# A change to a kernel

A Trainium2 kernel in raw Bass. Each change is traced through the code before it is run; then its result is given, and at the end why.

## The inputs

From the reference program:

~~~python
kernel_name = 'mk_adaln_ffn_d1_seqx_r4_35b4e8'
~~~

The reference program's inputs, by name, type and shape:

~~~text
x: float32 [128, 64, 1024]
cond_128: float32 [128, 128]
L0_cond_W0: float32 [128, 128]
L0_cond_b0: float32 [128]
L0_cond_W1: float32 [128, 128]
L0_cond_b1: float32 [128]
L0_cond_W2: float32 [128, 8]
L0_cond_b2: float32 [8]
L0_cond_weight: float32 [8, 64, 64, 1]
L0_cond_bias_k: float32 [8, 64]
L0_ffn_W_base: float32 [1024, 1024]
L0_ffn_b_base: float32 [1024]
L0_ffn_W_router: float32 [8, 1024]
L0_ffn_A: float32 [8, 16, 1024]
L0_ffn_B: float32 [8, 1024, 16]
~~~

## The kernel

This version passes the check below. Parts that the changes do not touch are left out, as marked.

~~~python
from contextlib import ExitStack
import numpy as np
import concourse.bass as bass
from concourse import mybir
ALU = mybir.AluOpType
ACT = mybir.ActivationFunctionType
F32 = mybir.dt.float32
F32R = mybir.dt.float32r
U32 = mybir.dt.uint32
AX_X = mybir.AxisListType.X
P = 128
BATCH, CH, D = 128, 64, 1024
HID = 128
KERNELS = 8
EXPERTS, RANK = 8, 16
ER = EXPERTS * RANK
PAIR = P // CH
TILES = BATCH // PAIR
UNITS = TILES // 2
BANK = 512
AR = ER + EXPERTS
WIDE = AR + D
HALF = WIDE // 2
PART = HALF // 2
CHUNKS = 4
XBLOCK = CHUNKS * P
WBLOCK = CHUNKS * HALF
CUTS = (0, 384, 772, WIDE)
PIECES = 3
LORA_SCALE = 2.0
ROUTE_STEPS = 9
B11, B21, T1, B22, T2, T4, T3 = range(7)
B12 = T4
PRODUCTS, FIRST_PRODUCTS, FIRST_SPLITS = 7, 8, 4
AT = {"A11": 1, "A12": 2, "S2": 3, "S1": 4, "S3": 5, "S4": 6, "A22": 7}
FIRST_PRODUCT = {("A11", B11): 1, ("A21", B11): 2, ("A12", B21): 3, ("A22", B21): 4, ("A11", B12): 5,
                 ("A21", B12): 6, ("A12", B22): 7, ("A22", B22): 8}
FIRST_SPLIT = {"A11": 1, "A21": 2, "A12": 3, "A22": 4}
FIRST_SLOT = {"A11": 0, "A12": 1, "A21": 2, "A22": 3}
WEIGHT = {"A11": B11, "A12": B21, "S2": T2, "S1": T1, "S3": T3, "S4": B22, "A22": T4}
LAST_AT = {"A11": 1, "A12": 2, "S2": 3, "S1": 4, "S4": 5, "S3": 6, "A22": 7}
SLOT = {"A11": 0, "A12": 1, "S2": 2, "S1": 3, "S3": 0, "S4": 1, "A22": 2}
SLOTS = 4
RAW = {"A11": 0, "A12": 1, "A21": 2, "A22": 3, "S2": 0, "S4": 1, "S3": 2}
SUM_AT = {"S1": 1, "S3": 2, "S2": 3, "S4": 4}
SMALL = {}
# ... lines 47 to 51 left out
SMALL_COLS = _at
KEEP_COLS = P + 2 * EXPERTS
GROUPS, GROUP_ROWS = 4, 32
GROUP_COLS = CH * CH // GROUPS
MIX_COLS = GROUP_COLS + P
O_BANK, T_BANK = 4, 7
O_BANKS = (4, 5, 6)
def accumulators(u):
    return (0, 2) if u % 2 == 0 else (2, 0)
LAST_BANKS = (1, 2, 0)
def out_columns(piece):
    first = max(CUTS[piece], AR)
    return slice(first - AR, CUTS[piece + 1] - AR), slice(first - CUTS[piece], CUTS[piece + 1] - CUTS[piece])
def build(nc, x, xT, small, keep, mix_w, wide, b_base, bT, out):
# ... lines 66 to 69 left out
    agg_w_dram = nc.dram_tensor("agg_w_rows", (BATCH * CH, CH), F32, kind="Internal").ap()
    agg_w_pairs = agg_w_dram.rearrange("(t p) o -> t p o", p=P)
    with ExitStack() as ctx:
        def sb(name, shape, dt=F32):
            return ctx.enter_context(nc.sbuf_tensor(name, shape, dt))
        def sem(name):
            return ctx.enter_context(nc.semaphore(name))
# ... lines 77 to 81 left out
        ones_r = sb("ones_r", [P, P], F32R)
# ... lines 83 to 103 left out
        with ExitStack() as start_ctx:
            def start_sb(name, shape, dt=F32):
                return start_ctx.enter_context(nc.sbuf_tensor(name, shape, dt))
# ... lines 107 to 110 left out
            small_sb = start_sb("small_sb", [P, SMALL_COLS])
            ones = start_sb("ones", [P, P])
# ... lines 113 to 124 left out
        b_hi = sb("b_hi", [P, D], F32R)
        b_lo = sb("b_lo", [P, D], F32R)
# ... lines 127 to 133 left out
        ps = ctx.enter_context(nc.psum_tensor("ps", [P, 8, BANK], F32))
        hwT = ps[:, T_BANK, 0:P]
        small_in = sem("small_in")
        keep_in = sem("keep_in")
        mix_w_in = sem("mix_w_in")
        b11_in = [sem("b11_in0"), sem("b11_in1")]
        b12_in = sem("b12_in")
        b21_in = sem("b21_in")
        b22_in = sem("b22_in")
        bT_in = sem("bT_in")
        bias_out_in = sem("bias_out_in")
        zeroed = sem("zeroed")
        ones_done = sem("ones_done")
# ... lines 147 to 158 left out
        w_lo_done = sem("w_lo_done")
        t_made = sem("t_made")
        b_hi_done = sem("b_hi_done")
        b_lo_done = sem("b_lo_done")
# ... lines 163 to 165 left out
        first_xT_in = [sem("first_xT_in0"), sem("first_xT_in1")]
# ... lines 167 to 171 left out
        x_lo_done = sem("x_lo_done")
# ... lines 173 to 175 left out
        product_mm = sem("product_mm")
# ... lines 177 to 179 left out
        z11_summed = sem("z11_summed")
# ... lines 181 to 200 left out
        SPLIT_AT = {"B11": 2, "B21": 3, "B12": 4, "T1": 5, "B22": 6, "T2": 7, "T3": 8, "T4": 9}
        B11_CHUNKS = [slice(0, 2), slice(2, 4)]
        T_AT = {"T1": 1, "T2": 2, "T4": 3, "T3": 4}
        def weight_parts(w):
            return (t3_hi, t3_lo) if w == T3 else (w_hi[:, w, :, :], w_lo[:, w, :, :])
        def chunked(stage):
            return stage.rearrange("p (j n) -> p j n", n=HALF)
        b11_stage = t_stage = chunked(w_stage[:, 0, :])
        b2_stage = t4_stage = chunked(w_stage[:, 1, :])
        b12_stage = chunked(b12_sb[:])
        b22_stage = chunked(b22_sb[:])
        bT_stage = x_sb[:, 1, :]
        def tile_no(u, side):
            return u * 2 + side
        def products(u, name):
            return u * PRODUCTS + (FIRST_PRODUCTS - PRODUCTS + AT[name])
        def splits(u, name):
            return u * PRODUCTS + (FIRST_SPLITS - PRODUCTS + AT[name])
        def sums(u, name):
            return u * 4 + (SUM_AT[name] - 4)
        def raw(name):
            return s1_sb[:] if name == "S1" else xT_sb[:, RAW[name], :]
        def halves(z):
            return z[:, 0:HALF].rearrange("p (k n) -> p k n", k=2), z[:, HALF:WIDE].rearrange("p (k n) -> p k n", k=2)
        z_hi_left, z_hi_right = halves(z_hi)
        z_lo_left, z_lo_right = halves(z_lo)
        def acc(first):
            return ps[:, first:first + 2, 0:PART]
        def columns(k):
            return slice(CUTS[k], CUTS[k + 1])
        def width(k):
            return CUTS[k + 1] - CUTS[k]
        def units(eng, unit):
            for u in (1, 2):
                unit(u, u, u == 1)
            with eng.Fori(0, (UNITS - 4) // 2) as turn:
                for i in range(2):
                    unit(turn * 2 + (3 + i), 1 + i)
        LAST = UNITS - 1
        def last_products(name):
            return products(LAST, "A11") - 1 + LAST_AT[name]
        block = ctx.enter_context(nc.Block())
        @block.sync
        def _(sp):
            def load_mix(u, side):
                pair = agg_w_pairs[tile_no(u, side)]
                for par in range(PAIR):
                    blk = slice(par * CH, (par + 1) * CH)
                    sp.dma_start(mix[blk, side, blk], pair[blk, :]).then_inc(mix_in[side], 16)
            def load_first_mix(side):
                for par in range(PAIR):
                    b, blk = side * PAIR + par, slice(par * CH, (par + 1) * CH)
                    sp.dma_start(mix[blk, side, blk], agg_w[b:b + 1, :].rearrange("b (i o) -> b i o", i=CH)
                                 ).then_inc(mix_in[side], 16)
            def load_xT(u):
                sp.dma_start(xT_sb[:].rearrange("p b n -> p (b n)"), xT_units[u]).then_inc(xT_in, 16)
            def store(u, side):
                sp.wait_ge(out_done, tile_no(u, side) + 1)
                sp.dma_start(out_tiles[tile_no(u, side)], x_sb[:, side, :]).then_inc(stored[side], 16)
            sp.dma_start(small_sb[:], small).then_inc(small_in, 16)
            sp.dma_start(xT_sb[:, 0, :], xT_units[0][:, 0:XBLOCK]).then_inc(first_xT_in[0], 16)
            for h, js in enumerate(B11_CHUNKS):
                cols = slice(js.start * HALF, js.stop * HALF)
                sp.dma_start(w_stage[:, 0, cols], wide_blocks[0][:, cols]).then_inc(b11_in[h], 16)
            sp.dma_start(keep_sb[:], keep).then_inc(keep_in, 16)
            sp.dma_start(xT_sb[:, 1:4, :].rearrange("p b n -> p (b n)"), xT_units[0][:, XBLOCK:]
                         ).then_inc(first_xT_in[1], 16)
            sp.dma_start(w_stage[:, 1, :], wide_blocks[2]).then_inc(b21_in, 16)
            for r in range(GROUPS):
                rows = slice(r * GROUP_ROWS, r * GROUP_ROWS + KERNELS)
                sp.dma_start(mix_w_sb[rows, :], mix_w[r * KERNELS:(r + 1) * KERNELS, :]).then_inc(mix_w_in, 16)
            sp.dma_start(b12_sb[:], wide_blocks[1]).then_inc(b12_in, 16)
            sp.dma_start(b22_sb[:], wide_blocks[3]).then_inc(b22_in, 16)
            sp.wait_ge(x_lo_done, FIRST_SPLITS)
            load_xT(1)
            sp.wait_ge(zeroed, 2)
            for n in range(2):
                sp.wait_ge(agg_done[n], 4)
            load_first_mix(0)
            load_first_mix(1)
            sp.dma_start(agg_w_dram.rearrange("(b i) o -> b (i o)", b=BATCH), agg_w[:]).then_inc(agg_w_out, 16)
            sp.dma_start(bias_out[:], b_base.partition_broadcast(P)).then_inc(bias_out_in, 16)
            for side in range(2):
                sp.wait_ge(mix_in[side], 16 * PAIR)
            sp.wait_ge(agg_w_out, 16)
            sp.dma_start(bT_stage, bT).then_inc(bT_in, 16)
            sp.wait_ge(mix_lo_done, 2)
            load_mix(1, 0)
            load_mix(1, 1)
            def unit(u, par, first=False):
                store(u - 1, 0)
                sp.wait_ge(mix_lo_done, tile_no(u, 0) + 1)
                load_mix(u + 1, 0)
                sp.wait_ge(x_lo_done, splits(u, "A22"))
                load_xT(u + 1)
                store(u - 1, 1)
                sp.wait_ge(mix_lo_done, tile_no(u, 1) + 1)
                load_mix(u + 1, 1)
            units(sp, unit)
# ... lines 300 to 306 left out
        def _(pe):
            def block_part(bank, s, w, part, start, chunks=slice(0, CHUNKS)):
                dst, cols = ps[:, bank + part, 0:PART], slice(part * PART, (part + 1) * PART)
                high, low = weight_parts(w)
                for c in range(chunks.start, chunks.stop):
                    rows, last = slice(c * P, (c + 1) * P), c == CHUNKS - 1
                    first = start and c == 0
                    nc.tensor.matmul(dst, x_hi[:, s, rows], high[:, c, cols], start=first, stop=False,
                                     skip_group_check=True)
                    nc.tensor.matmul(dst, x_hi[:, s, rows], low[:, c, cols], start=False, stop=False,
                                     skip_group_check=True)
                    mm = nc.tensor.matmul(dst, x_lo[:, s, rows], high[:, c, cols], start=False, stop=last,
                                          skip_group_check=True)
                return mm
            def first_product(bank, name, w, start):
                for part in range(2):
                    mm = block_part(bank, FIRST_SLOT[name], w, part, start)
                mm.then_inc(product_mm, 1)
            def product_part(bank, name, part, start):
                return block_part(bank, SLOT[name], WEIGHT[name], part, start)
            def product(bank, name, start):
                for part in range(2):
                    mm = product_part(bank, name, part, start)
                mm.then_inc(product_mm, 1)
            def column_sums(bank, w, start=False, stop=False):
                high, low = weight_parts(w)
                for part in range(2):
                    dst, cols = ps[:, bank + part, 0:PART], slice(part * PART, (part + 1) * PART)
                    for c in range(CHUNKS):
                        nc.tensor.matmul(dst, ones_r[:], high[:, c, cols], start=start and c == 0, stop=False)
                        mm = nc.tensor.matmul(dst, ones_r[:], low[:, c, cols], start=False,
                                              stop=stop and c == CHUNKS - 1)
                if stop:
                    mm.then_inc(col_mm, 1)
            def mixed(side, k, bank=None):
                dst = ps[:, O_BANK + k if bank is None else bank, 0:width(k)]
                nc.tensor.matmul(dst, mix_hi[:, side, :], z_hi[:, columns(k)], start=True, stop=False)
                nc.tensor.matmul(dst, mix_lo[:, side, :], z_hi[:, columns(k)], start=False, stop=False)
                return nc.tensor.matmul(dst, mix_hi[:, side, :], z_lo[:, columns(k)], start=False, stop=True)
            def mix_upper(u):
                pe.wait_ge(mix_lo_done, tile_no(u, 0) + 1)
                pe.wait_ge(z11_lo_done, u + 1)
                mixed(0, 0).then_inc(ar_mm, 1)
                pe.wait_ge(z12_lo_done, u + 1)
                mixed(0, 1)
                mixed(0, 2).then_inc(mixed_mm, 1)
            def mix_lower(u):
                pe.wait_ge(mix_lo_done, tile_no(u, 1) + 1)
                pe.wait_ge(z22_lo_done, u + 1)
                pe.wait_ge(out_done, tile_no(u, 0) + 1)
                mixed(1, 0).then_inc(ar_mm, 1)
                mixed(1, 1)
                mixed(1, 2).then_inc(mixed_mm, 1)
            def expert_part(stat, mov, banks):
                for k in range(PIECES):
                    res, at = out_columns(k)
                    mm = nc.tensor.matmul(ps[:, banks[k], at], stat[:], mov[:, res], start=False, stop=True,
                                          skip_group_check=True)
                return mm
            def experts(u, side, banks=O_BANKS):
                pe.wait_ge(hwT_hi_done, tile_no(u, side) + 1)
                expert_part(hwT_hi, b_hi, banks)
                expert_part(hwT_hi, b_lo, banks)
                pe.wait_ge(hwT_lo_done, tile_no(u, side) + 1)
                expert_part(hwT_lo, b_hi, banks).then_inc(out_mm, 1)
            def transpose_hw(u, side):
                pe.wait_ge(hw_done, tile_no(u, side) + 1)
                nc.tensor.transpose(hwT, hw[:], ident).then_inc(hwT_mm, 1)
            def chain(dst, stat, mov, done):
                nc.tensor.matmul(dst, stat, mov, start=True, stop=True).then_inc(done, 1)
            def aggregate(half):
                for r in range(GROUPS):
                    rows = slice(r * GROUP_ROWS, r * GROUP_ROWS + KERNELS)
                    chain(ps[:, O_BANK + r, :], attT[rows, :], mix_w_sb[rows, half * BANK:(half + 1) * BANK], agg_mm)
            pe.wait_ge(small_in, 16)
            chain(ps[:, 4, 0:BATCH], small_sb[:, SMALL["w0"]], small_sb[:, SMALL["condT"]], cond_mm)
            pe.wait_ge(gelu_done, 1)
            chain(ps[:, 5, 0:BATCH], small_sb[:, SMALL["w1"]], h1T[:], cond_mm)
            pe.wait_ge(gelu_done, 2)
            chain(ps[:, 4, 0:KERNELS], h2T[:], small_sb[:, SMALL["w2"]], cond_mm)
            a, b = accumulators(0)
            pe.wait_ge(x_lo_done, FIRST_SPLIT["A11"])
            for h, js in enumerate(B11_CHUNKS):
                pe.wait_ge(w_lo_done, h + 1)
                for part in range(2):
                    mm = block_part(b, FIRST_SLOT["A11"], B11, part, True, js)
            mm.then_inc(product_mm, 1)
            pe.wait_ge(keep_in, 16)
            pe.wait_ge(att_step, 4)
            nc.tensor.transpose(ps[:, 5, 0:BATCH], att[:], ident).then_inc(cond_mm, 1)
            pe.wait_ge(x_lo_done, FIRST_SPLIT["A21"])
            first_product(a, "A21", B11, True)
            pe.wait_ge(mix_w_in, 16 * GROUPS)
            pe.wait_ge(attT_done, 1)
            aggregate(0)
            pe.wait_ge(x_lo_done, FIRST_SPLIT["A12"])
            pe.wait_ge(w_lo_done, SPLIT_AT["B21"])
            first_product(b, "A12", B21, False)
            for n in range(2):
                pe.wait_ge(agg_done[n], 2)
            aggregate(1)
            pe.wait_ge(x_lo_done, FIRST_SPLIT["A22"])
            first_product(a, "A22", B21, False)
            pe.wait_ge(ones_done, 1)
            for n in range(2):
                pe.wait_ge(agg_done[n], 4)
            chain(ps[:, O_BANK, 0:BATCH], mix_w_sb[0:KERNELS, GROUP_COLS:MIX_COLS], attT[0:KERNELS, :], agg_b_mm)
            column_sums(O_BANK + 2, B11, start=True)
            column_sums(O_BANK + 2, B21, stop=True)
            pe.wait_ge(w_lo_done, SPLIT_AT["B12"])
            pe.wait_ge(z11_summed, 1)
            first_product(b, "A11", B12, True)
            pe.wait_ge(agg_b_done, 2)
            first_product(O_BANK, "A21", B12, True)
            pe.wait_ge(col_sum_done, 1)
            column_sums(O_BANK + 2, B12, start=True)
            pe.wait_ge(w_lo_done, SPLIT_AT["B22"])
            first_product(b, "A12", B22, False)
            first_product(O_BANK, "A22", B22, False)
# ... lines 426 to 428 left out
            mix_upper(0)
            def unit(u, par, first=False):
                a, b = accumulators(par)
                pe.wait_ge(z12_summed, u)
                pe.wait_ge(x_lo_done, splits(u, "A11"))
                product(a, "A11", True)
                pe.wait_ge(z21_lo_done, u)
                pe.wait_ge(x_lo_done, splits(u, "A12"))
                product_part(b, "A12", 0, True)
                transpose_hw(u - 1, 0)
                product_part(b, "A12", 1, True).then_inc(product_mm, 1)
                if first:
                    pe.wait_ge(b_lo_done, 1)
                experts(u - 1, 0)
                pe.wait_ge(p1_saved, u)
                if first:
                    pe.wait_ge(w_lo_done, SPLIT_AT["T2"])
                pe.wait_ge(x_lo_done, splits(u, "S2"))
                product(a, "S2", False)
                mix_lower(u - 1)
                pe.wait_ge(z11_summed, u + 1)
                pe.wait_ge(x_lo_done, splits(u, "S1"))
                product(b, "S1", True)
                pe.wait_ge(u2_saved, u)
                if first:
                    pe.wait_ge(w_lo_done, SPLIT_AT["T3"])
                pe.wait_ge(x_lo_done, splits(u, "S3"))
                product_part(a, "S3", 0, False)
                transpose_hw(u - 1, 1)
                product_part(a, "S3", 1, False).then_inc(product_mm, 1)
                experts(u - 1, 1)
                pe.wait_ge(p5_saved, u)
                pe.wait_ge(x_lo_done, splits(u, "S4"))
                product(b, "S4", False)
                pe.wait_ge(z22_summed, u + 1)
                if first:
                    pe.wait_ge(w_lo_done, SPLIT_AT["T4"])
                pe.wait_ge(x_lo_done, splits(u, "A22"))
                product(a, "A22", False)
                pe.wait_ge(out_done, tile_no(u - 1, 1) + 1)
                mix_upper(u)
# ... lines 470 to 513 left out
        def _(act):
            def x_high(name):
                nc.scalar.copy(x_hi[:, SLOT[name], :], raw(name)).then_inc(x_hi_done, 1)
            def mix_high(u, side):
                act.wait_ge(mix_in[side], u * (16 * PAIR) + 16 * PAIR)
                nc.scalar.copy(mix_hi[:, side, :], mix[:, side, :]).then_inc(mix_hi_done, 1)
            def gate(u, side):
                act.wait_ge(routed, tile_no(u, side) * ROUTE_STEPS + 4)
                nc.scalar.activation(ratio[:], top_gap[:], ACT.Exp).then_inc(ratio_done, 1)
            def hwT_high(u, side):
                act.wait_ge(hwT_mm, tile_no(u, side) + 1)
                nc.scalar.copy(hwT_hi[:], hwT).then_inc(hwT_hi_done, 1)
            def save(dst, first, done):
                nc.scalar.copy(dst[:], acc(first)).then_inc(done, 1)
            def z11_high(u):
                act.wait_ge(z11_summed, u + 1)
                nc.scalar.copy(z_hi_left, sum1[:]).then_inc(z11_hi_done, 1)
            def z12_high(u):
                act.wait_ge(z12_summed, u + 1)
                nc.scalar.copy(z_hi_right, sum2[:]).then_inc(z12_hi_done, 1)
            def z21_high(u, a):
                act.wait_ge(mixed_mm, tile_no(u, 0) + 1)
                act.wait_ge(product_mm, u * PRODUCTS + FIRST_PRODUCTS)
                nc.scalar.copy(z_hi_left, acc(a)).then_inc(z21_hi_done, 1)
            def z22_high(u):
                act.wait_ge(z22_summed, u + 1)
                nc.scalar.copy(z_hi_right, sum3[:]).then_inc(z22_hi_done, 1)
            def first_x_high(name):
                nc.scalar.copy(x_hi[:, FIRST_SLOT[name], :], xT_sb[:, RAW[name], :]).then_inc(x_hi_done, 1)
            def split_weight(n, stage, js=slice(0, CHUNKS)):
                nc.scalar.copy(weight_parts(n)[0][:, js, :], stage[:, js, :]).then_inc(w_hi_done, 1)
            def aggregated(half):
                for r in range(2, GROUPS):
                    act.wait_ge(agg_mm, half * GROUPS + r + 1)
                    at = r * GROUP_COLS + half * BANK
                    nc.scalar.copy(agg_w[:, at:at + BANK], ps[:, O_BANK + r, :]).then_inc(agg_done[1], 1)
            def column_sum(half):
                act.wait_ge(col_mm, half + 1)
                cols = col_sum[:, half * HALF:(half + 1) * HALF].rearrange("p (k n) -> p k n", k=2)
                nc.scalar.copy(cols, acc(O_BANK + 2)).then_inc(col_sum_done, 1)
            act.wait_ge(small_in, 16)
            act.wait_ge(cond_mm, 1)
            nc.scalar.activation(h1T[:], ps[:, 4, 0:BATCH], ACT.Gelu,
                                 bias=small_sb[:, SMALL["b0"]]).then_inc(gelu_done, 1)
            act.wait_ge(cond_mm, 2)
            nc.scalar.activation(h2T[:], ps[:, 5, 0:BATCH], ACT.Gelu,
                                 bias=small_sb[:, SMALL["b1"]]).then_inc(gelu_done, 1)
            act.wait_ge(first_xT_in[0], 16)
            first_x_high("A11")
            act.wait_ge(b11_in[0], 16)
            split_weight(B11, b11_stage, B11_CHUNKS[0])
            act.wait_ge(att_step, 2)
            nc.scalar.activation(score_exp[:], score[:], ACT.Exp, bias=neg_max[:, 0:1],
                                 accum_out=exp_sum[:, 0:1]).then_inc(score_exped, 1)
            act.wait_ge(b11_in[1], 16)
            split_weight(B11, b11_stage, B11_CHUNKS[1])
            act.wait_ge(first_xT_in[1], 16)
            first_x_high("A21")
            act.wait_ge(cond_mm, 4)
            nc.scalar.copy(attT[:], ps[:, 5, 0:BATCH]).then_inc(attT_done, 1)
            act.wait_ge(b21_in, 16)
            split_weight(B21, b2_stage)
            first_x_high("A12")
            first_x_high("A22")
            aggregated(0)
            act.wait_ge(zeroed, 2)
            nc.scalar.copy(ones_r[:], ones[:]).then_inc(ones_done, 1)
            act.wait_ge(b12_in, 16)
            split_weight(B12, b12_stage)
            aggregated(1)
            a, b = accumulators(0)
            act.wait_ge(product_mm, FIRST_PRODUCT["A12", B21])
            save(sum1, b, z11_summed)
            act.wait_ge(t_made, T_AT["T1"])
            split_weight(T1, t_stage)
            act.wait_ge(b22_in, 16)
            split_weight(B22, b22_stage)
            z11_high(0)
            column_sum(0)
            for side in range(2):
                mix_high(0, side)
            act.wait_ge(t_made, T_AT["T2"])
            split_weight(T2, t_stage)
            act.wait_ge(xT_in, 16)
            act.wait_ge(product_mm, FIRST_PRODUCT["A11", B12])
            x_high("A11")
            act.wait_ge(product_mm, FIRST_PRODUCT["A12", B22])
            save(sum2, b, z12_summed)
            z12_high(0)
            x_high("A12")
            act.wait_ge(product_mm, FIRST_PRODUCT["A22", B22])
            save(sum3, O_BANK, z22_summed)
            column_sum(1)
            act.wait_ge(t_made, T_AT["T3"])
            split_weight(T3, t_stage)
            act.wait_ge(bT_in, 16)
            nc.scalar.copy(b_hi[:], bT_stage).then_inc(b_hi_done, 1)
            split_weight(T4, t4_stage)
            def unit(u, par, first=False):
                a, b = accumulators(par)
                z21_high(u - 1, b)
                act.wait_ge(s_made, sums(u, "S2"))
                x_high("S2")
                x_high("S1")
                z22_high(u - 1)
                gate(u - 1, 0)
                mix_high(u, 0)
                act.wait_ge(product_mm, products(u, "A11"))
                save(sum1, a, p1_saved)
                x_high("S3")
                hwT_high(u - 1, 0)
                act.wait_ge(s_made, sums(u, "S4"))
                act.wait_ge(product_mm, products(u, "A12"))
                x_high("S4")
                act.wait_ge(product_mm, products(u, "S2"))
                save(sum2, a, u2_saved)
                x_high("A22")
                act.wait_ge(mixed_mm, tile_no(u - 1, 1) + 1)
                mix_high(u, 1)
                gate(u - 1, 1)
                act.wait_ge(product_mm, products(u, "S1"))
                save(sum3, b, p5_saved)
                hwT_high(u - 1, 1)
                z11_high(u)
                act.wait_ge(xT_in, u * 16 + 16)
                act.wait_ge(product_mm, products(u, "S3"))
                x_high("A11")
                z12_high(u)
                act.wait_ge(product_mm, products(u, "S4"))
                x_high("A12")
            units(act, unit)
# ... lines 645 to 652 left out
            mix_high(u, 0)
            act.wait_ge(product_mm, last_products("A11"))
            save(sum1, a, p1_saved)
            x_high("S3")
            hwT_high(u - 1, 0)
            act.wait_ge(s_made, sums(u, "S4"))
            act.wait_ge(product_mm, last_products("A12"))
            x_high("S4")
            act.wait_ge(product_mm, last_products("S2"))
            x_high("A22")
            save(sum2, a, u2_saved)
# ... lines 664 to 682 left out
            def mix_low(u, side):
                pool.wait_ge(mix_hi_done, tile_no(u, side) + 1)
                nc.gpsimd.tensor_tensor(mix_lo[:, side, :], mix[:, side, :], mix_hi[:, side, :].bitcast(F32),
                                        ALU.subtract).then_inc(mix_lo_done, 1)
            def add_x(u, side):
                t = tile_no(u, side)
                pool.wait_ge(biased, t + 1)
                pool.dma_start(x_sb[:, side, :], x_tiles[t], accum_op=ALU.add).then_inc(x_in[side], 16)
# ... lines 691 to 694 left out
            def unit(u, par, first=False):
                mix_low(u, 0)
                mix_low(u, 1)
                add_x(u, 0)
                add_x(u, 1)
# ... lines 700 to 705 left out
        def _(dve):
            def x_low(u, name):
                dve.wait_ge(x_hi_done, splits(u, name))
                nc.vector.tensor_tensor(x_lo[:, SLOT[name], :], raw(name), x_hi[:, SLOT[name], :].bitcast(F32),
                                        ALU.subtract).then_inc(x_lo_done, 1)
            def make_s1(u):
                nc.vector.tensor_tensor(raw("S1"), raw("A21"), raw("A22"), ALU.add).then_inc(s_made, 1)
            def make_s3(u):
                dve.wait_ge(s_made, sums(u, "S1"))
                nc.vector.tensor_tensor(raw("S3"), raw("A11"), raw("A21"), ALU.subtract).then_inc(s_made, 1)
            def make_s2(u):
                dve.wait_ge(s_made, sums(u, "S3"))
                nc.vector.tensor_tensor(raw("S2"), raw("S1"), raw("A11"), ALU.subtract).then_inc(s_made, 1)
            def make_s4(u):
                dve.wait_ge(s_made, sums(u, "S2"))
                nc.vector.tensor_tensor(raw("S4"), raw("A12"), raw("S2"), ALU.subtract).then_inc(s_made, 1)
            def add_acc(dst, first, done):
                nc.vector.tensor_tensor(dst[:], acc(first), dst[:], ALU.add).then_inc(done, 1)
            def z11_low(u):
                dve.wait_ge(z11_hi_done, u + 1)
                nc.vector.tensor_tensor(z_lo_left, sum1[:], z_hi_left.bitcast(F32), ALU.subtract
                                        ).then_inc(z11_lo_done, 1)
            def z12_low(u):
                dve.wait_ge(z12_hi_done, u + 1)
                nc.vector.tensor_tensor(z_lo_right, sum2[:], z_hi_right.bitcast(F32), ALU.subtract
                                        ).then_inc(z12_lo_done, 1)
            def z21_low(u, a):
                dve.wait_ge(z21_hi_done, u + 1)
                nc.vector.tensor_tensor(z_lo_left, acc(a), z_hi_left.bitcast(F32), ALU.subtract
                                        ).then_inc(z21_lo_done, 1)
            def z22_low(u):
                dve.wait_ge(z22_hi_done, u + 1)
                nc.vector.tensor_tensor(z_lo_right, sum3[:], z_hi_right.bitcast(F32), ALU.subtract
                                        ).then_inc(z22_lo_done, 1)
            def route(u, side, bank=O_BANK):
                t = tile_no(u, side)
                step = t * ROUTE_STEPS
                dve.wait_ge(ar_mm, t + 1)
                logits, lora = slice(ER, AR), slice(0, ER)
                nc.vector.scalar_tensor_tensor(ar[:, logits], col_sum[:, logits], agg_b[:, bass.ds(t, 1)],
                                               ps[:, bank, logits], ALU.mult, ALU.add).then_inc(routed, 1)
                dve.wait_ge(routed, step + 1)
                nc.vector.scalar_tensor_tensor(ar[:, lora], col_sum[:, lora], agg_b[:, bass.ds(t, 1)],
                                               ps[:, bank, lora], ALU.mult, ALU.add).then_inc(routed, 1)
                nc.vector.max(top_val[:], ar[:, logits]).then_inc(routed, 1)
                dve.wait_ge(routed, step + 3)
                nc.vector.tensor_tensor(top_gap[:], top_val[:, 1:2], top_val[:, 0:1],
                                        ALU.subtract).then_inc(routed, 1)
                nc.vector.max_index(top_idx[:], top_val[:], ar[:, logits]).then_inc(routed, 1)
                dve.wait_ge(routed, step + 5)
                nc.vector.tensor_tensor(picked[:], expert_no,
                                        top_idx[:, 0:2].unsqueeze(2).to_broadcast([P, 2, EXPERTS]),
                                        ALU.is_equal).then_inc(routed, 1)
                dve.wait_ge(ratio_done, t + 1)
                nc.vector.tensor_scalar(scaled_sum[:], ratio[:], 1.0 / LORA_SCALE, 1.0 / LORA_SCALE,
                                        ALU.mult, ALU.add).then_inc(routed, 1)
                dve.wait_ge(routed, step + 6)
                nc.vector.scalar_tensor_tensor(expert_w[:], picked[:, 1, :], ratio[:, 0:1], picked[:, 0, :],
                                               ALU.mult, ALU.add).then_inc(routed, 1)
                dve.wait_ge(routed, step + 7)
                nc.vector.reciprocal(first_w[:], scaled_sum[:]).then_inc(routed, 1)
                dve.wait_ge(routed, step + 9)
                nc.vector.scalar_tensor_tensor(
                    hw[:].rearrange("p (e r) -> p e r", e=EXPERTS),
                    ar[:, lora].rearrange("p (e r) -> p e r", e=EXPERTS), first_w[:, 0:1],
                    expert_w[:].unsqueeze(2).to_broadcast([P, EXPERTS, RANK]), ALU.mult, ALU.mult).then_inc(hw_done, 1)
            def hwT_low(u, side):
                dve.wait_ge(hwT_hi_done, tile_no(u, side) + 1)
                nc.vector.tensor_tensor(hwT_lo[:], hwT, hwT_hi[:].bitcast(F32), ALU.subtract).then_inc(hwT_lo_done, 1)
            def result(u, side):
                t = tile_no(u, side)
                dve.wait_ge(x_in[side], u * 16 + 16)
                dve.wait_ge(out_mm, t + 1)
                res, at = out_columns(0)
                nc.vector.tensor_tensor(x_sb[:, side, res], ps[:, O_BANK, at], x_sb[:, side, res], ALU.add)
                rest = x_sb[:, side, res.stop:D].rearrange("p (k n) -> p k n", k=2)
                nc.vector.tensor_tensor(rest, ps[:, O_BANK + 1:O_BANK + 3, out_columns(1)[1]], rest,
                                        ALU.add).then_inc(out_done, 1)
            def put_biases(u, side):
                nc.vector.scalar_tensor_tensor(x_sb[:, side, :], col_sum[:, AR:WIDE],
                                               agg_b[:, bass.ds(tile_no(u, side), 1)], bias_out[:], ALU.mult, ALU.add
                                               ).then_inc(biased, 1)
            def split_weight(n, at, stage, js=slice(0, CHUNKS)):
                dve.wait_ge(w_hi_done, at)
                high, low = weight_parts(n)
                nc.vector.tensor_tensor(low[:, js, :], stage[:, js, :], high[:, js, :].bitcast(F32),
                                        ALU.subtract).then_inc(w_lo_done, 1)
            def first_x_low(name):
                dve.wait_ge(x_hi_done, FIRST_SPLIT[name])
                nc.vector.tensor_tensor(x_lo[:, FIRST_SLOT[name], :], xT_sb[:, RAW[name], :],
                                        x_hi[:, FIRST_SLOT[name], :].bitcast(F32), ALU.subtract).then_inc(x_lo_done, 1)
            def make_t(dst, left, right):
                nc.vector.tensor_tensor(dst, left, right, ALU.subtract).then_inc(t_made, 1)
            def aggregated(half):
                for r in range(2):
                    dve.wait_ge(agg_mm, half * GROUPS + r + 1)
                    at = r * GROUP_COLS + half * BANK
                    nc.vector.tensor_copy(agg_w[:, at:at + BANK], ps[:, O_BANK + r, :]).then_inc(agg_done[0], 1)
            nc.vector.memset(att[:], 0.0).then_inc(att_step, 1)
            first_x_low("A11")
            split_weight(B11, 1, b11_stage, B11_CHUNKS[0])
            dve.wait_ge(small_in, 16)
            dve.wait_ge(cond_mm, 3)
            nc.vector.tensor_tensor(score[:], ps[:, 4, 0:KERNELS], small_sb[:, SMALL["b2"]],
                                    ALU.add).then_inc(att_scored, 1)
            dve.wait_ge(att_scored, 1)
            nc.vector.tensor_reduce(neg_max[:], score[:], AX_X, ALU.max, negate=True).then_inc(att_step, 1)
            dve.wait_ge(score_exped, 1)
            nc.vector.reciprocal(exp_inv[:], exp_sum[:]).then_inc(att_step, 1)
            dve.wait_ge(att_step, 3)
            nc.vector.tensor_scalar(att[:].rearrange("p (r k) -> p r k", r=GROUPS)[:, :, 0:KERNELS],
                                    score_exp[:].unsqueeze(1).to_broadcast([P, GROUPS, KERNELS]),
                                    exp_inv[:, 0:1], None, ALU.mult).then_inc(att_step, 1)
            split_weight(B11, 2, b11_stage, B11_CHUNKS[1])
            first_x_low("A21")
            split_weight(B21, SPLIT_AT["B21"], b2_stage)
            first_x_low("A12")
            first_x_low("A22")
            aggregated(0)
            dve.wait_ge(b12_in, 16)
            dve.wait_ge(w_lo_done, SPLIT_AT["B11"])
            make_t(t_stage, b12_stage, b11_stage)
            split_weight(B12, SPLIT_AT["B12"], b12_stage)
            aggregated(1)
            dve.wait_ge(agg_b_mm, 1)
            for par in range(PAIR):
                rows = slice(par * CH, (par + 1) * CH)
                of_tiles = ps[rows, O_BANK, 0:BATCH].rearrange("p (t par) -> p t par", par=PAIR)[:, :, par]
                nc.vector.tensor_copy(agg_b[rows, :], of_tiles).then_inc(agg_b_done, 1)
            split_weight(T1, SPLIT_AT["T1"], t_stage)
            split_weight(B22, SPLIT_AT["B22"], b22_stage)
            dve.wait_ge(w_lo_done, SPLIT_AT["T1"])
            dve.wait_ge(t_made, T_AT["T1"])
            make_t(t_stage, b22_stage, t_stage)
            z11_low(0)
# ... lines 841 to 843 left out
            split_weight(T2, SPLIT_AT["T2"], t_stage)
            make_t(t4_stage, b2_stage, t_stage)
            x_low(1, "A11")
            z12_low(0)
            dve.wait_ge(w_lo_done, SPLIT_AT["T2"])
            dve.wait_ge(t_made, T_AT["T4"])
            make_t(t_stage, b22_stage, b12_stage)
            x_low(1, "A12")
            dve.wait_ge(x_lo_done, splits(1, "A11"))
            make_s2(1)
            dve.wait_ge(bias_out_in, 16)
# ... lines 855 to 857 left out
            def unit(u, par, first=False):
                a, b = accumulators(par)
                z21_low(u - 1, b)
                route(u - 1, 0)
                x_low(u, "S2")
                z22_low(u - 1)
                if first:
                    dve.wait_ge(b_hi_done, 1)
                    nc.vector.tensor_tensor(b_lo[:], bT_stage, b_hi[:].bitcast(F32), ALU.subtract
                                            ).then_inc(b_lo_done, 1)
                hwT_low(u - 1, 0)
                x_low(u, "S1")
                dve.wait_ge(p1_saved, u)
                dve.wait_ge(product_mm, products(u, "A12"))
                add_acc(sum1, b, z11_summed)
                result(u - 1, 0)
                if first:
                    split_weight(T3, SPLIT_AT["T3"], t_stage)
                    dve.wait_ge(b_lo_done, 1)
                    put_biases(0, 1)
                x_low(u, "S3")
                dve.wait_ge(x_lo_done, splits(u, "A12"))
                make_s4(u)
                x_low(u, "S4")
                x_low(u, "A22")
                if first:
                    split_weight(T4, SPLIT_AT["T4"], t4_stage)
                route(u - 1, 1)
                hwT_low(u - 1, 1)
                dve.wait_ge(stored[0], u * 16)
                z11_low(u)
                put_biases(u, 0)
                dve.wait_ge(p5_saved, u)
                dve.wait_ge(product_mm, products(u, "S3"))
                add_acc(sum3, a, z22_summed)
                result(u - 1, 1)
                dve.wait_ge(xT_in, u * 16 + 16)
                make_s1(u + 1)
                make_s3(u + 1)
                x_low(u + 1, "A11")
                dve.wait_ge(u2_saved, u)
                dve.wait_ge(product_mm, products(u, "S4"))
                add_acc(sum2, b, z12_summed)
                z12_low(u)
                x_low(u + 1, "A12")
                dve.wait_ge(x_lo_done, splits(u + 1, "A11"))
                dve.wait_ge(stored[1], u * 16)
                make_s2(u + 1)
                put_biases(u, 1)
# ... lines 907 to 915 left out
            dve.wait_ge(p1_saved, u)
            dve.wait_ge(product_mm, last_products("A12"))
            add_acc(sum1, b, z11_summed)
            result(u - 1, 0)
# ... lines 920 to 952 left out
def kernel(x, cond_128, L0_cond_W0, L0_cond_b0, L0_cond_W1, L0_cond_b1, L0_cond_W2, L0_cond_b2,
# ... lines 954 to 956 left out
    def lay(a):
        return np.ascontiguousarray(a)
    x = np.asarray(x)
    small = np.zeros((P, SMALL_COLS), x.dtype)
# ... lines 961 to 969 left out
    keep[:, P:] = np.tile(np.arange(EXPERTS), 2)
# ... lines 971 to 975 left out
    mix_w[:, :, GROUP_COLS:] = np.tile(np.asarray(L0_cond_bias_k), (1, PAIR))
# ... lines 977 to 987 left out
    ins = [nc.dram_tensor("in_" + name, a.shape, mybir.dt.from_np(a.dtype), kind="ExternalInput").ap()
           for name, a in arrays.items()]
    out = nc.dram_tensor("result", (BATCH * CH, D), F32, kind="ExternalOutput").ap()
# ... lines 991 to 994 left out
~~~

## The check

Each version is built for the chip and then run in the instruction-level simulator with its race detector on. The run must end, and the outputs must be finite and agree with the reference within bounds. A version can fail by a data race, a semaphore race, a deadlock, NaN or inf, wrong values, a read of memory that it has not written, or a refusal by the build. The simulator fills memory that was never written with NaN and refuses most reads of bytes that still belong to an earlier tile. The race detector takes semaphore waits and drains, with what follows from them, as order. Queue order serves between TensorE's matmuls and transposes, except in the row-tile case below; on another engine it does not order a compute instruction's write after an earlier compute instruction's read, whatever the distance. It also counts as data races, when nothing orders them, two engines on one PSUM bank and 32-partition quadrant, reads included; two matmuls from different row tiles of one tiling mode into one bank and quadrant; and two Pool instructions in which different Q7 cores both read or both write the same 16 partitions, the cores being counted from each operand's start partition. A wait on an engine's compute instruction covers its earlier compute instructions. Most reads of SBUF or PSUM bytes last written under another tensor's name are refused, padding included.

## Change 1, to the kernel above

~~~diff
--- before.py
+++ after.py
@@ -257,11 +257,12 @@
             def store(u, side):
                 sp.wait_ge(out_done, tile_no(u, side) + 1)
                 sp.dma_start(out_tiles[tile_no(u, side)], x_sb[:, side, :]).then_inc(stored[side], 16)
-            sp.dma_start(small_sb[:], small).then_inc(small_in, 16)
             sp.dma_start(xT_sb[:, 0, :], xT_units[0][:, 0:XBLOCK]).then_inc(first_xT_in[0], 16)
             for h, js in enumerate(B11_CHUNKS):
                 cols = slice(js.start * HALF, js.stop * HALF)
                 sp.dma_start(w_stage[:, 0, cols], wide_blocks[0][:, cols]).then_inc(b11_in[h], 16)
+                if h == 0:
+                    sp.dma_start(small_sb[:], small).then_inc(small_in, 16)
             sp.dma_start(keep_sb[:], keep).then_inc(keep_in, 16)
             sp.dma_start(xT_sb[:, 1:4, :].rearrange("p b n -> p (b n)"), xT_units[0][:, XBLOCK:]
                          ).then_inc(first_xT_in[1], 16)
@@ -378,44 +379,48 @@
                 for r in range(GROUPS):
                     rows = slice(r * GROUP_ROWS, r * GROUP_ROWS + KERNELS)
                     chain(ps[:, O_BANK + r, :], attT[rows, :], mix_w_sb[rows, half * BANK:(half + 1) * BANK], agg_mm)
+            a, b = accumulators(0)
+            pe.wait_ge(x_lo_done, FIRST_SPLIT["A11"])
+            pe.wait_ge(w_lo_done, 1)
+            for part in range(2):
+                block_part(b, FIRST_SLOT["A11"], B11, part, True, B11_CHUNKS[0])
             pe.wait_ge(small_in, 16)
             chain(ps[:, 4, 0:BATCH], small_sb[:, SMALL["w0"]], small_sb[:, SMALL["condT"]], cond_mm)
+            pe.wait_ge(w_lo_done, 2)
+            for part in range(2):
+                mm = block_part(b, FIRST_SLOT["A11"], B11, part, True, B11_CHUNKS[1])
+            mm.then_inc(product_mm, 1)
             pe.wait_ge(gelu_done, 1)
             chain(ps[:, 5, 0:BATCH], small_sb[:, SMALL["w1"]], h1T[:], cond_mm)
+            pe.wait_ge(x_lo_done, FIRST_SPLIT["A21"])
+            block_part(a, FIRST_SLOT["A21"], B11, 0, True)
             pe.wait_ge(gelu_done, 2)
             chain(ps[:, 4, 0:KERNELS], h2T[:], small_sb[:, SMALL["w2"]], cond_mm)
-            a, b = accumulators(0)
-            pe.wait_ge(x_lo_done, FIRST_SPLIT["A11"])
-            for h, js in enumerate(B11_CHUNKS):
-                pe.wait_ge(w_lo_done, h + 1)
-                for part in range(2):
-                    mm = block_part(b, FIRST_SLOT["A11"], B11, part, True, js)
-            mm.then_inc(product_mm, 1)
+            block_part(a, FIRST_SLOT["A21"], B11, 1, True).then_inc(product_mm, 1)
+            pe.wait_ge(x_lo_done, FIRST_SPLIT["A12"])
+            pe.wait_ge(w_lo_done, SPLIT_AT["B21"])
+            block_part(b, FIRST_SLOT["A12"], B21, 0, False)
             pe.wait_ge(keep_in, 16)
             pe.wait_ge(att_step, 4)
             nc.tensor.transpose(ps[:, 5, 0:BATCH], att[:], ident).then_inc(cond_mm, 1)
-            pe.wait_ge(x_lo_done, FIRST_SPLIT["A21"])
-            first_product(a, "A21", B11, True)
+            block_part(b, FIRST_SLOT["A12"], B21, 1, False).then_inc(product_mm, 1)
             pe.wait_ge(mix_w_in, 16 * GROUPS)
             pe.wait_ge(attT_done, 1)
             aggregate(0)
-            pe.wait_ge(x_lo_done, FIRST_SPLIT["A12"])
-            pe.wait_ge(w_lo_done, SPLIT_AT["B21"])
-            first_product(b, "A12", B21, False)
+            pe.wait_ge(x_lo_done, FIRST_SPLIT["A22"])
+            first_product(a, "A22", B21, False)
             for n in range(2):
                 pe.wait_ge(agg_done[n], 2)
             aggregate(1)
-            pe.wait_ge(x_lo_done, FIRST_SPLIT["A22"])
-            first_product(a, "A22", B21, False)
+            pe.wait_ge(w_lo_done, SPLIT_AT["B12"])
+            pe.wait_ge(z11_summed, 1)
+            first_product(b, "A11", B12, True)
             pe.wait_ge(ones_done, 1)
             for n in range(2):
                 pe.wait_ge(agg_done[n], 4)
             chain(ps[:, O_BANK, 0:BATCH], mix_w_sb[0:KERNELS, GROUP_COLS:MIX_COLS], attT[0:KERNELS, :], agg_b_mm)
             column_sums(O_BANK + 2, B11, start=True)
             column_sums(O_BANK + 2, B21, stop=True)
-            pe.wait_ge(w_lo_done, SPLIT_AT["B12"])
-            pe.wait_ge(z11_summed, 1)
-            first_product(b, "A11", B12, True)
             pe.wait_ge(agg_b_done, 2)
             first_product(O_BANK, "A21", B12, True)
             pe.wait_ge(col_sum_done, 1)
@@ -551,41 +556,40 @@
                 act.wait_ge(col_mm, half + 1)
                 cols = col_sum[:, half * HALF:(half + 1) * HALF].rearrange("p (k n) -> p k n", k=2)
                 nc.scalar.copy(cols, acc(O_BANK + 2)).then_inc(col_sum_done, 1)
+            act.wait_ge(first_xT_in[0], 16)
+            first_x_high("A11")
+            for h, js in enumerate(B11_CHUNKS):
+                act.wait_ge(b11_in[h], 16)
+                split_weight(B11, b11_stage, js)
+            act.wait_ge(first_xT_in[1], 16)
+            first_x_high("A21")
             act.wait_ge(small_in, 16)
             act.wait_ge(cond_mm, 1)
             nc.scalar.activation(h1T[:], ps[:, 4, 0:BATCH], ACT.Gelu,
                                  bias=small_sb[:, SMALL["b0"]]).then_inc(gelu_done, 1)
+            act.wait_ge(b21_in, 16)
+            split_weight(B21, b2_stage)
             act.wait_ge(cond_mm, 2)
             nc.scalar.activation(h2T[:], ps[:, 5, 0:BATCH], ACT.Gelu,
                                  bias=small_sb[:, SMALL["b1"]]).then_inc(gelu_done, 1)
-            act.wait_ge(first_xT_in[0], 16)
-            first_x_high("A11")
-            act.wait_ge(b11_in[0], 16)
-            split_weight(B11, b11_stage, B11_CHUNKS[0])
+            first_x_high("A12")
+            first_x_high("A22")
             act.wait_ge(att_step, 2)
             nc.scalar.activation(score_exp[:], score[:], ACT.Exp, bias=neg_max[:, 0:1],
                                  accum_out=exp_sum[:, 0:1]).then_inc(score_exped, 1)
-            act.wait_ge(b11_in[1], 16)
-            split_weight(B11, b11_stage, B11_CHUNKS[1])
-            act.wait_ge(first_xT_in[1], 16)
-            first_x_high("A21")
+            act.wait_ge(zeroed, 2)
+            nc.scalar.copy(ones_r[:], ones[:]).then_inc(ones_done, 1)
             act.wait_ge(cond_mm, 4)
             nc.scalar.copy(attT[:], ps[:, 5, 0:BATCH]).then_inc(attT_done, 1)
-            act.wait_ge(b21_in, 16)
-            split_weight(B21, b2_stage)
-            first_x_high("A12")
-            first_x_high("A22")
-            aggregated(0)
-            act.wait_ge(zeroed, 2)
-            nc.scalar.copy(ones_r[:], ones[:]).then_inc(ones_done, 1)
             act.wait_ge(b12_in, 16)
             split_weight(B12, b12_stage)
-            aggregated(1)
+            aggregated(0)
             a, b = accumulators(0)
             act.wait_ge(product_mm, FIRST_PRODUCT["A12", B21])
             save(sum1, b, z11_summed)
             act.wait_ge(t_made, T_AT["T1"])
             split_weight(T1, t_stage)
+            aggregated(1)
             act.wait_ge(b22_in, 16)
             split_weight(B22, b22_stage)
             z11_high(0)
@@ -597,6 +601,8 @@
             act.wait_ge(xT_in, 16)
             act.wait_ge(product_mm, FIRST_PRODUCT["A11", B12])
             x_high("A11")
+            act.wait_ge(bT_in, 16)
+            nc.scalar.copy(b_hi[:], bT_stage).then_inc(b_hi_done, 1)
             act.wait_ge(product_mm, FIRST_PRODUCT["A12", B22])
             save(sum2, b, z12_summed)
             z12_high(0)
@@ -604,11 +610,6 @@
             act.wait_ge(product_mm, FIRST_PRODUCT["A22", B22])
             save(sum3, O_BANK, z22_summed)
             column_sum(1)
-            act.wait_ge(t_made, T_AT["T3"])
-            split_weight(T3, t_stage)
-            act.wait_ge(bT_in, 16)
-            nc.scalar.copy(b_hi[:], bT_stage).then_inc(b_hi_done, 1)
-            split_weight(T4, t4_stage)
             def unit(u, par, first=False):
                 a, b = accumulators(par)
                 z21_high(u - 1, b)
@@ -625,12 +626,17 @@
                 act.wait_ge(s_made, sums(u, "S4"))
                 act.wait_ge(product_mm, products(u, "A12"))
                 x_high("S4")
+                if first:
+                    act.wait_ge(t_made, T_AT["T3"])
+                    split_weight(T3, t_stage)
                 act.wait_ge(product_mm, products(u, "S2"))
                 save(sum2, a, u2_saved)
                 x_high("A22")
                 act.wait_ge(mixed_mm, tile_no(u - 1, 1) + 1)
                 mix_high(u, 1)
                 gate(u - 1, 1)
+                if first:
+                    split_weight(T4, t4_stage)
                 act.wait_ge(product_mm, products(u, "S1"))
                 save(sum3, b, p5_saved)
                 hwT_high(u - 1, 1)
@@ -803,36 +809,36 @@
                     nc.vector.tensor_copy(agg_w[:, at:at + BANK], ps[:, O_BANK + r, :]).then_inc(agg_done[0], 1)
             nc.vector.memset(att[:], 0.0).then_inc(att_step, 1)
             first_x_low("A11")
-            split_weight(B11, 1, b11_stage, B11_CHUNKS[0])
+            for h, js in enumerate(B11_CHUNKS):
+                split_weight(B11, h + 1, b11_stage, js)
+            first_x_low("A21")
+            split_weight(B21, SPLIT_AT["B21"], b2_stage)
             dve.wait_ge(small_in, 16)
             dve.wait_ge(cond_mm, 3)
             nc.vector.tensor_tensor(score[:], ps[:, 4, 0:KERNELS], small_sb[:, SMALL["b2"]],
                                     ALU.add).then_inc(att_scored, 1)
             dve.wait_ge(att_scored, 1)
             nc.vector.tensor_reduce(neg_max[:], score[:], AX_X, ALU.max, negate=True).then_inc(att_step, 1)
+            first_x_low("A12")
             dve.wait_ge(score_exped, 1)
             nc.vector.reciprocal(exp_inv[:], exp_sum[:]).then_inc(att_step, 1)
             dve.wait_ge(att_step, 3)
             nc.vector.tensor_scalar(att[:].rearrange("p (r k) -> p r k", r=GROUPS)[:, :, 0:KERNELS],
                                     score_exp[:].unsqueeze(1).to_broadcast([P, GROUPS, KERNELS]),
                                     exp_inv[:, 0:1], None, ALU.mult).then_inc(att_step, 1)
-            split_weight(B11, 2, b11_stage, B11_CHUNKS[1])
-            first_x_low("A21")
-            split_weight(B21, SPLIT_AT["B21"], b2_stage)
-            first_x_low("A12")
             first_x_low("A22")
-            aggregated(0)
             dve.wait_ge(b12_in, 16)
             dve.wait_ge(w_lo_done, SPLIT_AT["B11"])
             make_t(t_stage, b12_stage, b11_stage)
+            aggregated(0)
             split_weight(B12, SPLIT_AT["B12"], b12_stage)
             aggregated(1)
+            split_weight(T1, SPLIT_AT["T1"], t_stage)
             dve.wait_ge(agg_b_mm, 1)
             for par in range(PAIR):
                 rows = slice(par * CH, (par + 1) * CH)
                 of_tiles = ps[rows, O_BANK, 0:BATCH].rearrange("p (t par) -> p t par", par=PAIR)[:, :, par]
                 nc.vector.tensor_copy(agg_b[rows, :], of_tiles).then_inc(agg_b_done, 1)
-            split_weight(T1, SPLIT_AT["T1"], t_stage)
             split_weight(B22, SPLIT_AT["B22"], b22_stage)
             dve.wait_ge(w_lo_done, SPLIT_AT["T1"])
             dve.wait_ge(t_made, T_AT["T1"])
@@ -844,6 +850,8 @@
             split_weight(T2, SPLIT_AT["T2"], t_stage)
             make_t(t4_stage, b2_stage, t_stage)
             x_low(1, "A11")
+            dve.wait_ge(b_hi_done, 1)
+            nc.vector.tensor_tensor(b_lo[:], bT_stage, b_hi[:].bitcast(F32), ALU.subtract).then_inc(b_lo_done, 1)
             z12_low(0)
             dve.wait_ge(w_lo_done, SPLIT_AT["T2"])
             dve.wait_ge(t_made, T_AT["T4"])
@@ -861,31 +869,27 @@
                 route(u - 1, 0)
                 x_low(u, "S2")
                 z22_low(u - 1)
-                if first:
-                    dve.wait_ge(b_hi_done, 1)
-                    nc.vector.tensor_tensor(b_lo[:], bT_stage, b_hi[:].bitcast(F32), ALU.subtract
-                                            ).then_inc(b_lo_done, 1)
                 hwT_low(u - 1, 0)
                 x_low(u, "S1")
                 dve.wait_ge(p1_saved, u)
                 dve.wait_ge(product_mm, products(u, "A12"))
                 add_acc(sum1, b, z11_summed)
                 result(u - 1, 0)
+                x_low(u, "S3")
+                dve.wait_ge(x_lo_done, splits(u, "A12"))
+                make_s4(u)
+                x_low(u, "S4")
                 if first:
                     split_weight(T3, SPLIT_AT["T3"], t_stage)
                     dve.wait_ge(b_lo_done, 1)
                     put_biases(0, 1)
-                x_low(u, "S3")
-                dve.wait_ge(x_lo_done, splits(u, "A12"))
-                make_s4(u)
-                x_low(u, "S4")
                 x_low(u, "A22")
-                if first:
-                    split_weight(T4, SPLIT_AT["T4"], t4_stage)
                 route(u - 1, 1)
                 hwT_low(u - 1, 1)
                 dve.wait_ge(stored[0], u * 16)
                 z11_low(u)
+                if first:
+                    split_weight(T4, SPLIT_AT["T4"], t4_stage)
                 put_biases(u, 0)
                 dve.wait_ge(p5_saved, u)
                 dve.wait_ge(product_mm, products(u, "S3"))
~~~

### Trace

1. The hunks, in order.
- SP: the `small_sb` load moves behind the first B11 chunk load (`small_in`).
- PE start: A11×B11 is split around the `w0` chain. A21×B11 and A12×B21 are interleaved with the cond chains (banks 4, 5). A22×B21 precedes `aggregate(1)`, and A11×B12 precedes the `agg_b` chain.
- ACT start: the A11, B11 and A21 splits come before the Gelus, and `ones_r`, `attT`, `aggregated(0/1)`, B12 and T1 are reordered.
- ACT: `b_hi` moves up; the T3 and T4 splits move into unit 1.
- DVE start: B11, A21 and B21 come before `score`; `make_t` T1 precedes `aggregated(0)`; T1 low precedes the `agg_b` copies.
- DVE: `b_lo` moves before `z12_low(0)`; T3 low, `put_biases(0, 1)` and T4 low move later in unit 1.

2. Do the counted positions still name the right increments?
- `x_hi_done` and `x_lo_done`: A11 1, A21 2, A12 3, A22 4, on ACT and on DVE, as in `FIRST_SPLIT`.
- `w_hi_done` and `w_lo_done`: B11 1 and 2, B21 3, B12 4, T1 5, B22 6, T2 7, T3 8, T4 9, on both engines.
- `product_mm`: A11B11 1, A21B11 2, A12B21 3, A22B21 4, A11B12 5, then 6, 7, 8.
- `cond_mm`: w0 1, w1 2, w2 3, transpose 4. `att_step` is 1 to 4 from DVE alone.
Every count matches its constant, and each semaphore keeps one incrementing engine.

3. Does splitting A11×B11 restart accumulation? `first = start and c == 0`: chunk 0 has c = 0, 1 and clears banks 2 and 3. The second call has c = 2, 3, with no start and with stop at c = 3. The intervening `w0` chain starts in bank 4. The Trainium skill's PSUM page limits the clear to the output's own bank, so the partial sums in banks 2 and 3 survive. The A21 halves go to bank 0 and then bank 1, each starting once. A12 adds to banks 2 and 3 with start False.

4. Can the new start sequence deadlock? ACT does A11, both B11 chunks and A21 without PE. DVE follows with A11 low and w_lo 1, 2. PE issues w0, `cond_mm` reaches 1, ACT does Gelu 1, then B21. DVE's B21 low waits for `w_hi_done` 3, which needs only Gelu 1 and a DMA. PE's w1 needs w_lo 2 and `gelu_done` 1; Gelu 2 follows and then w2. DVE scores and `att_step` reaches 2. ACT's A12 and A22 high precede its `att_step` wait and depend on nothing later. DVE's A12 low follows, then `score_exped`, `att_step` 4, the transpose and `attT`. PE's wait for x_lo 3 comes after w2, so no cycle forms.

5. And the aggregation? `aggregate(0)` waits for `attT_done`. DVE does A22 low, T1 made, banks 4 and 5. ACT does B12 high, banks 6 and 7. PE passes A22 (x_lo 4) and both `agg_done` at 2, then `aggregate(1)`. Its next waits are w_lo 4, given by DVE before `aggregated(1)`, and `z11_summed` 1, given by ACT after `product_mm` 3. ACT's `aggregated(1)` sits behind T1 high, whose `t_made` 1 is already reachable. DVE's T1 low needs w_hi 5, which ACT gives before `aggregated(1)`. `agg_done` 4 then releases `agg_b`. This closes.

6. PSUM banks.
- `save(sum1, b)` reads banks 2 and 3 after `product_mm` 3; PE is then on banks 0, 1 or 4 to 7, and A11×B12 into 2 and 3 waits for `z11_summed`.
- Bank 4: w2 waits for Gelu 2, hence for Gelu 1's read; the score read is behind `att_step` 4 and `attT_done`.
- Bank 5: the transpose follows Gelu 2 through `att_step` 4.
- `aggregate(1)` and the column sums keep their `agg_done` waits. The aggregate row tiles use banks 4 + r, one each.
No pair is left unordered.

7. Stages. `make_t(t_stage, b12_stage, b11_stage)` overwrites the B11 stage after `w_lo_done` 2, which follows ACT's reads through w_hi 2. T2 overwrites T1 after w_lo 5. T4 and T3 are made as before. ACT's T3 high waits for `t_made` 4, which also covers T4 made at 3, so the unguarded T4 split is ordered. `B12 = T4` shares a slot: before writing it, ACT has waited for `product_mm` 8 and `col_mm` 2, so B12's PE readers are finished. Nothing printed rewrites either stage in between.

8. Early `b_hi`: does bT arrive? SP needs `agg_done` 4, `mix_in` and `agg_w_out`, none behind this ACT instruction. The bytes of `x_sb[:, 1, :]` are then overwritten by `put_biases(0, 1)`, which waits for `b_lo_done`; that follows ACT's read through `b_hi_done`.

9. `b_hi` and `b_lo` are allocated after `start_ctx` closes, so they reuse its bytes. Could a start tensor still be read? Before `b_hi`, ACT runs `column_sum(0)` (`col_mm` 1), which follows on PE the `agg_b` chain, both aggregates, `ones_done` and all cond steps. Thus `small_sb`, `ones` and any attention buffer are dead, though A11×B12 now precedes `agg_b`. A reuse of `agg_w` is covered too: SP waits for `mix_in` and `agg_w_out` before bT, so `bT_in` covers those reads. The open case is `b12_sb` and `b22_sb`: `make_t(t_stage, b22_stage, b12_stage)` reads them on DVE after `b_lo`, while formerly `b_hi` followed `t_made` 4. Their allocation is left out, so an overlap cannot be shown.

10. Unit 1 ordering. DVE reaches x_low S4 after ACT's `x_high("S4")`, whose `s_made` 4 and `product_mm` 10 need nothing from T3. ACT's T3 split precedes its wait for S2, and PE's S3 waits for w_lo 8. `put_biases(0, 1)` is later, delaying Pool's `add_x(0, 1)`; nothing DVE meets before it needs a Pool result behind it: `result(0, 0)` uses `x_in[0]` from tile 0. T4 high follows `gate(0, 1)`, fed by `route(0, 1)`, before DVE's T4 wait. PE's A22 waits for w_lo 9, while `z11_low(1)` needs only `z11_high(1)`, after S1 and `hwT_high(0, 1)`. No cycle appears.

11. `b_lo` precedes `z12_low(0)`: ACT's `b_hi` does not wait for z12, and PE's products 6 to 8 depend on earlier DVE work. `b_lo` reads `b_hi` after its increment, and PE in unit 1 still waits for `b_lo_done`.

12. The printed lines show no fault. The riskiest new access is the early `b_hi` write into reused start memory; `col_mm` 1 and `bT_in` close it for the start tensors seen, with the unseen placement of `b12_sb` and `b22_sb` as the remaining doubt. The forecast is a pass.

Verdict before the run: it passes the check (chance of passing: 73 in 100).

### Result

The version passed the check. It also gave the right result on a Trainium2 chip.

## Why change 1 passed

A near version deadlocked:

~~~text
DeadlockException: Deadlock detected!
simulate(): machine quiescent with 8 timeline(s) still parked — deadlock:
  Core 0: DVE waits for ACT, ACT waits for DVE.
  The program has branches, so an instruction said to be still to come may never run.
  Core 0: DVE is stuck at I-2412 (TensorTensor, kernel.py:797): w_hi_done (Sem124) is 7 and must be >= 8. ACT I-1908 (TensorCopy, kernel.py:549) would add 1, but comes 2 instructions after I-1905, where ACT is stuck; 1 more instruction would add to it.
[cut]
~~~

From that version to this one:

~~~diff
--- before.py
+++ after.py
@@ -876,19 +876,19 @@
                 add_acc(sum1, b, z11_summed)
                 result(u - 1, 0)
+                x_low(u, "S3")
+                dve.wait_ge(x_lo_done, splits(u, "A12"))
+                make_s4(u)
+                x_low(u, "S4")
                 if first:
                     split_weight(T3, SPLIT_AT["T3"], t_stage)
                     dve.wait_ge(b_lo_done, 1)
                     put_biases(0, 1)
-                x_low(u, "S3")
-                dve.wait_ge(x_lo_done, splits(u, "A12"))
-                make_s4(u)
-                x_low(u, "S4")
                 x_low(u, "A22")
-                if first:
-                    split_weight(T4, SPLIT_AT["T4"], t4_stage)
                 route(u - 1, 1)
                 hwT_low(u - 1, 1)
                 dve.wait_ge(stored[0], u * 16)
                 z11_low(u)
+                if first:
+                    split_weight(T4, SPLIT_AT["T4"], t4_stage)
                 put_biases(u, 0)
                 dve.wait_ge(p5_saved, u)
~~~

The riskiest place is unit 1, where the high splits of T3 and T4 moved into ACT's `unit`, under `if first:`. ACT now runs `x_high("S4")` behind `act.wait_ge(s_made, sums(u, "S4"))`, that is 4, and only then T3.

The deciding rule comes from the code: each engine meets its waits in queue order. DVE therefore must not wait for T3's high half before it has issued `make_s4(u)`. In this version `make_s4(u)` and `x_low(u, "S4")` stand before `split_weight(T3, ...)`, so ACT gets `s_made` 4 and raises `w_hi_done` to 8.

The near version had T3's low split first. Its message shows DVE stuck with `w_hi_done` at 7, needing 8, and ACT stuck at I-1905, before I-1908, which would add it. The shown part of the message does not name ACT's wait, but the code leaves only `s_made` 4: before its T3 wait DVE has passed `hwT_low(0, 0)`, so ACT is past `hwT_high(0, 0)`, and DVE has itself waited for `product_mm` 10 and issued `t_made` 4.

The T4 move removes a second cycle of the same form: ACT's T4 split follows `gate(u - 1, 1)`, which needs `route(u - 1, 1)`, and the near version had DVE's T4 split before that route (not run to that point). Now it follows `z11_low(u)`.

In the kernel before the change, ACT made both high halves before its units, so DVE's early splits could not block.

The trace in hindsight. Step 10 decided it: `s_made` 4 and `product_mm` 10 need nothing from T3, and T4 high is fed by `route(0, 1)` before DVE's T4 wait. Both recounted: sums(1, "S4") = 4 and products(1, "A12") = 10. 

Step 12 ranked the early `b_hi` write as riskiest, whereas the near version broke at the T3 order that step 10 had closed.

Step 9 left the placement of `b12_sb` and `b22_sb` open, because their allocation is left out. The pass under the race detector and the right result on the chip show no harm in these runs; the left-out allocation still does not show why.

To carry over. When one half of a split made on two engines moves later, check that the second engine issues everything the first waits for ahead of its half before it waits for that half. Here that means `make_s4` before T3 and `route` before T4.
